# A change to a kernel

A Trainium2 kernel in raw Bass. Each change is traced through the code before it is run; then its result is given, and at the end why.

## The inputs

The reference program's inputs, by name, type and shape:

~~~text
L0_attn_x: float32 [4, 1024, 128]
L0_attn_in_proj_w: float32 [512, 128]
L0_attn_in_proj_b: float32 [512]
L0_attn_conv_w: float32 [256, 1, 4]
L0_attn_conv_b: float32 [256]
L0_attn_x_proj_w: float32 [33, 256]
L0_attn_x_proj_b: float32 [33]
L0_attn_A_log: float32 [256, 16]
L0_attn_D: float32 [256]
L0_attn_out_proj_w: float32 [128, 256]
L0_attn_out_proj_b: float32 [128]
L0_attn_ln_gamma: float32 [128]
L0_attn_ln_beta: float32 [128]
L0_ffn_w_gate: float32 [352, 128]
L0_ffn_w_up: float32 [352, 128]
L0_ffn_w_down: float32 [128, 352]
~~~

## The kernel

This version passes the check below. Parts that the changes do not touch are left out, as marked.

~~~python
from contextlib import ExitStack
import concourse.bass as bass
from concourse import mybir
ALU = mybir.AluOpType
ACT = mybir.ActivationFunctionType
AX_X = mybir.AxisListType.X
F32 = mybir.dt.float32
I32 = mybir.dt.int32
P = 128
LN_EPS = 1e-5
FP4_BLOCK = 16
FP4_MAGIC = 0.75 * 2.0**23
TIE_DOWN = 1.0 - 2.0**-22
def mamba_fp4_ffn_kernel(
    nc: bass.Bass,
    x: bass.AP,
    in_proj_w: bass.AP,
    in_proj_b: bass.AP,
    conv_w: bass.AP,
    conv_b: bass.AP,
    x_proj_w: bass.AP,
    x_proj_b: bass.AP,
# ... lines 23 to 32 left out
):
    BATCH, SEQ, DM = x.shape
    DI = conv_w.shape[0]
    TAPS = conv_w.shape[2]
    N = A_log.shape[1]
    FF = w_gate.shape[0]
    HALF = SEQ // 2
    CH = HALF // P
    BLKS = DI // P
    DD = P // N
    QG = 4
    NT = P // DD
    IG = NT // QG
    FC = (FF + P - 1) // P
    FPAD = FC * P
    FREM = FF - (FC - 1) * P
    QF = FF // FP4_BLOCK
    assert DM == P and HALF == 512 and BLKS == 2 and N * DD == P and NT == QG * IG == 16
    assert FF % FP4_BLOCK == 0 and FC == 3 and DM % FP4_BLOCK == 0 and FREM % 32 == 0
    HALVES = 2 * BATCH
    FRONT, SCAN, GATE, EPI1, EPI2, EPI3, FRONT_Z = range(7)
    def parts_of(s):
        return tuple(0 <= s - lag < HALVES for lag in (0, 2, 3, 4, 5, 6, 1))
    SEGMENTS = []
# ... lines 57 to 61 left out
    DA_RING = 4
    DA_AHEAD = 2
    DBX_RING = 4
    DVE_TILES, POOL_TILES = 12, 4
    assert DBX_RING == QG and DVE_TILES + POOL_TILES == NT and POOL_TILES == IG
    H_RING = 2 * QG
    x_halves = x.rearrange("b (h c p) m -> p (b h) c m", p=P, c=CH)
    out_halves = out.rearrange("b (h c p) m -> p (b h) c m", p=P, c=CH)
    with ExitStack() as ctx:
        def sb(name, shape, dt=F32):
            return ctx.enter_context(nc.sbuf_tensor(name, shape, dt))
        def sem(name):
            return ctx.enter_context(nc.semaphore(name))
        ident = sb("ident", [P, P])
# ... lines 76 to 78 left out
        minus_half = sb("minus_half", [P, CH])
# ... lines 80 to 85 left out
        down_wT = sb("down_wT", [P, FC, P])
# ... lines 87 to 114 left out
        res = sb("res", [P, HALF])
        x1_ring = sb("x1_ring", [P, 2, HALF])
        x1qT = sb("x1qT", [P, HALF])
        out_sb = sb("out_sb", [P, CH, P])
# ... lines 119 to 121 left out
        ff_c = sb("ff_c", [P, CH * FPAD])
        hidden_shifted = ff_c[:, 0:CH * FF].rearrange("p (c m) -> p c m", c=CH)
        hqT = ff_c[:, :].rearrange("p (c m) -> p c m", c=CH)
        res3 = ff_c[:, 0:HALF]
        x1b = proj
        stats = sb("stats", [P, 3, CH, 6])
        mv = sb("mv", [P, 3, CH, 2])
        var_eps = sb("var_eps", [P, 3, CH])
        rstd = sb("rstd", [P, 3, CH])
        minus_mean = sb("minus_mean", [P, CH])
        amax = sb("amax", [P, CH * QF])
        scale = sb("scale", [P, CH * QF])
        scale_x1 = sb("scale_x1", [P, CH * DM // FP4_BLOCK])
        inv = sb("inv", [P, CH * QF])
        dbx_ps = ctx.enter_context(nc.psum_tensor("dbx_ps", [P, 2, 512], F32))
        y_ps = ctx.enter_context(nc.psum_tensor("y_ps", [P, 2, 512], F32))
        front_ps = ctx.enter_context(nc.psum_tensor("front_ps", [P, 2, 512], F32))
        epi_ps = ctx.enter_context(nc.psum_tensor("epi_ps", [P, 2, 512], F32))
        in_w_raw = hs[:, 0, 0:512].rearrange("p (k c) -> p k c", k=4)
# ... lines 141 to 144 left out
        FW = 2 * FC * P
# ... lines 146 to 152 left out
        stored = sem("stored")
# ... lines 154 to 175 left out
        half_scanned = sem("half_scanned")
        scanned = sem("scanned")
        hc_ready = sem("hc_ready")
        summed = sem("summed")
        gated = sem("gated")
        epi1_filled = sem("epi1_filled")
        epi1_drained = sem("epi1_drained")
        res_ready = sem("res_ready")
        var_ready = [sem(f"var_ready{n}") for n in range(3)]
        rstd_chain = sem("rstd_chain")
        rstd_ready = [sem(f"rstd_ready{n}") for n in range(3)]
        epi1_chain = sem("epi1_chain")
        xb_ready = sem("xb_ready")
        scaled = sem("scaled")
        s_ready = sem("s_ready")
        normed = sem("normed")
        x1q_ready = sem("x1q_ready")
        silu_ready = sem("silu_ready")
        epi2_filled = sem("epi2_filled")
        epi2_drained = sem("epi2_drained")
        epi2_chain = sem("epi2_chain")
# ... lines 197 to 199 left out
        last_res_ready = sem("last_res_ready")
        out_ready = sem("out_ready")
        SET_COLUMNS, SET_DVE = 1, 13
        EPI1_LINKS, EPI2_LINKS = 13, 9
        FFW_LINKS = 10 * -(-(FW + FF) // (4 * P))
        def wait_apart(engine, signal, value, held):
            if isinstance(value, int):
                engine.wait_ge(signal, value)
                return
            engine.reg_mov(held, value)
            engine.wait_ge(set_dve, SET_DVE)
            engine.wait_ge(signal, held)
        def steps(engine, body, before_scan=None):
            for s0, s1, parts in SEGMENTS:
                if s0 == 2 and before_scan:
                    before_scan()
                if s1 == s0 + 1:
                    body(s0, parts)
                else:
                    with engine.Fori(s0, s1) as s:
                        body(s, parts)
        def half_at(f):
            return (f & 3) * HALF
        def batch_at(t):
            return (t & 2) * HALF
        def x1_of(e):
            return x1_ring[:, bass.ds(e & 1, 1), :].rearrange("p a t -> p (a t)")
        def gate_up_banks(c, spare):
            return front_ps if spare and c % 2 else epi_ps
        def to_blocks(b, like):
            if len(like.shape) == 4:
                b = b.rearrange("p (c g) -> p c g", c=like.shape[1])
            return b.unsqueeze(len(b.shape)).broadcast_to(list(like.shape))
        def times_x(engine, t, k):
            channel = 32 * (k % QG) + DD * (k // QG)
            v = x_tok[:, bass.ds((t & 2) * CH, 2 * CH), bass.ds((t & 1) * P + channel, DD)]
            b = Bdt_tok[:, bass.ds((t & 2) * CH, 2 * CH), :]
            return engine.tensor_tensor(dbx[:, k % DBX_RING, :, :].rearrange("p c (d n) -> p c d n", n=N),
                                        v.unsqueeze(3).broadcast_to([P, 2 * CH, DD, N]),
                                        b.unsqueeze(2).broadcast_to([P, 2 * CH, DD, N]), ALU.mult)
        block = ctx.enter_context(nc.Block())
        @block.sync
        def _(sp):
            def load_x_front(f):
                sp.dma_start(x_front[:, :, :],
                             x_halves[:, bass.ds(f, 1), :, :].rearrange("p a c m -> p (a c) m")).then_inc(x_loaded, 16)
            sp.dma_start(in_w_raw, in_proj_w.rearrange("(k p) m -> p k m", p=P)).then_inc(w_loaded, 16)
            load_x_front(0)
            sp.dma_start(rows_raw[0:32, :], A_log.rearrange("(t a) n -> t (a n)", a=DD)).then_inc(w_loaded, 16)
            sp.dma_start(rows_raw[32:36, :], in_proj_b.rearrange("(r c) -> r c", c=P)).then_inc(w_loaded, 16)
            sp.dma_start(rows_raw[36:38, :], conv_b.rearrange("(r c) -> r c", c=P)).then_inc(w_loaded, 16)
            sp.dma_start(rows_raw[38:40, :], D.rearrange("(r c) -> r c", c=P)).then_inc(w_loaded, 16)
            sp.dma_start(rows_raw[40:41, :], out_proj_b.rearrange("(r c) -> r c", c=P)).then_inc(w_loaded, 16)
            sp.dma_start(conv_taps[:, :, :], conv_w.rearrange("(k p) o t -> p k (o t)", p=P)).then_inc(w_loaded, 16)
            sp.dma_start(xproj_raw, x_proj_w).then_inc(w_loaded, 16)
            sp.dma_start(xproj_b[:, :], x_proj_b.rearrange("(n a) -> n a", a=1)).then_inc(w_loaded, 16)
            sp.dma_start(gb_raw[:, 0:P], ln_gamma.rearrange("(a n) -> a n", a=1)).then_inc(w_loaded, 16)
            sp.dma_start(gb_raw[:, P:2 * P], ln_beta.rearrange("(a n) -> a n", a=1)).then_inc(w_loaded, 16)
            sp.dma_start(out_w_raw, out_proj_w).then_inc(w_loaded, 16)
            full = (FC - 1) * P
            sp.wait_ge(ffw_pad, 1)
            for n, w in enumerate((w_gate, w_up)):
                at = n * FC * P
                sp.dma_start(ffw_raw[:, at:at + full].rearrange("p (c m) -> p c m", m=P),
                             w[0:full, :].rearrange("(c p) m -> p c m", p=P)).then_inc(ffw_loaded, 16)
                sp.dma_start(ffw_raw[0:FREM, at + full:at + FC * P], w[full:FF, :]).then_inc(ffw_loaded, 16)
            sp.dma_start(ffw_raw[:, FW:FW + FF], w_down).then_inc(ffw_loaded, 16)
            def next_front(s):
                sp.wait_ge(front_filled, 13 * s + 1)
                load_x_front(s + 1)
            def residual_in(e):
                sp.wait_ge(s_ready, e)
                sp.dma_start(x_epi[:, :].rearrange("p (c m) -> p c m", m=P),
                             x_halves[:, bass.ds(e, 1), :, :].rearrange("p a c m -> p (a c) m"))\
                    .then_inc(xe_loaded, 16)
            def store(e):
                sp.wait_ge(out_ready, e + 1)
                sp.dma_start(out_halves[:, bass.ds(e, 1), :, :].rearrange("p a c m -> p (a c) m"),
                             out_sb[:, :, :]).then_inc(stored, 16)
            with sp.Fori(0, 4) as s:
                next_front(s)
            with sp.Fori(4, 6) as s:
                residual_in(s - 4)
                next_front(s)
            residual_in(2)
            next_front(6)
            store(0)
            with sp.Fori(7, HALVES + 4) as s:
                residual_in(s - 4)
                store(s - 6)
            store(HALVES - 2)
            store(HALVES - 1)
            sp.wait_ge(stored, 16 * HALVES)
        @block.gpsimd
        def _(pool):
            G = nc.gpsimd
# ... lines 296 to 304 left out
            G.memset(sel_C[:, :], 0.0).then_inc(consts, 1)
            pool.wait_ge(consts, 7)
            G.affine_select(out=ident[:, :], in_=ident[:, :], compare_op=ALU.not_equal, fill=1.0, base=0,
                            pattern=[[-1, P]], channel_multiplier=1).then_inc(consts, 1)
# ... lines 309 to 311 left out
            G.affine_select(out=sel_sum[:, :, :], in_=sel_sum[:, :, :], compare_op=ALU.is_ge, fill=0.0, base=0,
                            pattern=[[N * DD, IG], [-N, 32]], channel_multiplier=1).then_inc(consts, 1)
            pool.wait_ge(consts, 10)
            G.affine_select(out=sel_sum[:, :, :], in_=sel_sum[:, :, :], compare_op=ALU.is_ge, fill=0.0, base=N - 1,
                            pattern=[[-N * DD, IG], [N, 32]], channel_multiplier=-1).then_inc(consts, 1)
            pool.wait_ge(set_dve, SET_DVE)
            def softplus(f, stage):
                if stage == 0:
                    wait_apart(pool, sp_ready, f + 1, held)
                    G.tensor_scalar(sp_low[:, :], sp_exp[:, :], 1.0, -1.0, ALU.add, ALU.add).then_inc(dt_chain, 1)
                    pool.wait_ge(dt_chain, 3 * f + 1)
                    G.tensor_tensor(sp_low[:, :], sp_exp[:, :], sp_low[:, :], ALU.subtract).then_inc(dt_chain, 1)
                    pool.wait_ge(dt_chain, 3 * f + 2)
                    G.tensor_tensor(sp_low[:, :], sp_log[:, :], sp_low[:, :], ALU.add).then_inc(dt_chain, 1)
                    pool.wait_ge(dt_chain, 3 * f + 3)
                    G.tensor_tensor(dt_tok[:, :], sp_max[:, :], sp_low[:, :], ALU.add).then_inc(dt_ready, 1)
                if stage == 1:
                    pool.wait_ge(dt_ready, f + 1)
                    G.tensor_tensor(dt_diag[:, :, :], ident[:, :].unsqueeze(1).broadcast_to([P, CH, P]),
                                    dt_tok[:, :].unsqueeze(2).broadcast_to([P, CH, P]), ALU.mult)\
                        .then_inc(diag_ready, 1)
                    wait_apart(pool, dt_ready, f + 1, held)
                    G.tensor_tensor(Bdt_tok[:, bass.ds((f & 3) * CH, CH), :], ssm_tok[:, :, 0:N],
                                    dt_tok[:, :].unsqueeze(2).broadcast_to([P, CH, N]), ALU.mult)\
                        .then_inc(Bdt_ready, 1)
            def tile_times_x(t, k):
                if k < DBX_RING:
                    wait_apart(pool, front_drained, 13 * (t & 14) + 23, held)
                    wait_apart(pool, Bdt_ready, (t & 14) + 2, held)
                else:
                    wait_apart(pool, dbx_placed, 32 * t + 2 * (k - DBX_RING + 1), held)
                times_x(G, t, k).then_inc(dbx_ready_pool, 1)
            def times_C(t, k):
                wait_apart(pool, scanned, DA_RING - 1 + 16 * t + k + 1, held)
                h = hs[:, k % H_RING, :]
                G.tensor_tensor(h, h, C_rep[:, bass.ds(batch_at(t), SEQ)], ALU.mult).then_inc(hc_ready, 1)
            def rsqrt(e, n):
                pool.wait_ge(var_ready[n], e + 1)
                G.tensor_tensor(rstd[:, n, :], var_eps[:, n, :], minus_half[:, :], ALU.pow)\
                    .then_inc(rstd_ready[n], 1)
            def rsqrt_and_shift(e):
                pool.wait_ge(var_ready[1], e + 1)
                G.tensor_tensor(rstd[:, 1, :], var_eps[:, 1, :], minus_half[:, :], ALU.pow)\
                    .then_inc(rstd_chain, 1)
                pool.wait_ge(rstd_chain, e + 1)
                G.tensor_tensor(minus_mean[:, :], minus_mean[:, :], rstd[:, 1, :], ALU.mult)\
                    .then_inc(rstd_ready[1], 1)
            def silu_times_up(e2):
                pool.wait_ge(silu_ready, e2 + 1)
                G.tensor_tensor(ff_a[:, :, 0:FF], ff_a[:, :, 0:FF], ff_b[:, :, 0:FF], ALU.mult)\
                    .then_inc(hidden_ready, 1)
            def x_plus_beta(e):
                wait_apart(pool, res_ready, e + 1, held)
                v = x_epi[:, :].rearrange("p (c m) -> p c m", m=P)
                G.tensor_tensor(v, v, gamma_beta[:, 1:2, :].broadcast_to([P, CH, P]), ALU.add)\
                    .then_inc(xb_ready, 1)
            def hidden_times_scale(e2):
                wait_apart(pool, epi2_chain, EPI2_LINKS * (e2 + 1), held)
                q = ff_a[:, :, 0:FF].rearrange("p c (g w) -> p c g w", w=FP4_BLOCK)
                G.tensor_tensor(ff_b[:, :, 0:FF].rearrange("p c (g w) -> p c g w", w=FP4_BLOCK), q,
                                to_blocks(scale[:, :], q), ALU.mult).then_inc(hq_ready, 1)
            def body(s, parts):
                f, t, e, e2, e3 = s, s - 2, s - 4, s - 5, s - 6
                for k in range(NT):
                    if parts[EPI3] and k == 1:
                        rsqrt(e3, 2)
                    if parts[EPI2] and parts[SCAN] and k == 4:
                        silu_times_up(e2)
                    if parts[EPI1] and k == 9:
                        rsqrt_and_shift(e)
                    if parts[SCAN] and k % QG == 0:
                        tile_times_x(t, k + QG - 1)
                    if parts[SCAN]:
                        times_C(t, k)
                    if parts[EPI1]:
                        if k == 6:
                            rsqrt(e, 0)
                            x_plus_beta(e)
                    if parts[EPI2] and parts[SCAN] and k == 9:
                        hidden_times_scale(e2)
                    if parts[FRONT]:
                        if k == 13:
                            softplus(f, 0)
                            softplus(f, 1)
            steps(pool, body)
        @block.scalar
        def _(act):
            A = nc.scalar
            held = act.alloc_register("held_act")
            act.reg_mov(held, 0)
            act.wait_ge(set_dve, SET_COLUMNS)
            A.activation(A_neg[:, :], columns[:, 0:32], ACT.Exp).then_inc(set_act, 1)
            act.wait_ge(set_act, 1)
            A.activation(A_neg[:, :], A_neg[:, :], ACT.Copy, scale=-1.0).then_inc(set_act, 1)
            act.wait_ge(set_act, 2)
            act.wait_ge(set_dve, SET_DVE)
            act.wait_ge(consts, 7)
            def in_b(n):
                return columns[:, 32 + n:33 + n]
            def filled(f, n):
                act.wait_ge(front_filled, 13 * f + n + 1)
                return front_ps[:, n % 2, :]
            def drain_xT(f):
                A.activation(xT[:, :], filled(f, 0), ACT.Copy).then_inc(front_drained, 1)
            def drain_main(f, n):
                A.activation(x_main[:, n, bass.ds((f & 1) * HALF + TAPS - 1, HALF)], filled(f, 1 + n),
                             ACT.Identity, bias=in_b(n)).then_inc(front_drained, 1)
            def drain_z(f, n):
                A.activation(gate_z[:, n, bass.ds(half_at(f), HALF)], filled(f, 10 + n), ACT.Identity,
                             bias=in_b(2 + n)).then_inc(front_drained, 1)
            def silu_conv(f):
                for n in range(BLKS):
                    A.activation(xc[:, n, :], filled(f, 3 + n), ACT.Silu, bias=columns[:, 36 + n:37 + n])\
                        .then_inc(front_drained, 1)
            def silu_z(f):
                wait_apart(act, front_drained, 13 * f + 12, held)
                z = gate_z[:, :, bass.ds(half_at(f), HALF)]
                A.activation(z, z, ACT.Silu).then_inc(z_ready, 1)
            def D_times_x(f, n):
                act.wait_ge(front_drained, 13 * f + 5)
                A.activation(Dx[:, n, bass.ds(half_at(f), HALF)], xc[:, n, :], ACT.Copy,
                             scale=columns[:, 38 + n:39 + n]).then_inc(dx_ready, 1)
            def drain_ssm(f):
                A.activation(ssm_rows[:, :], filled(f, 5)[0:2 * N + 1, :], ACT.Identity,
                             bias=xproj_b[:, 0:1]).then_inc(front_drained, 1)
            def drain_C(f):
                A.activation(C_rep[:, bass.ds(half_at(f), HALF)], filled(f, 6), ACT.Copy).then_inc(front_drained, 1)
            def drain_ssm_tok(f):
                act.wait_ge(Bdt_ready, f)
                A.activation(ssm_tok[:, :, :],
                             filled(f, 7).rearrange("p (c w) -> p c w", c=CH)[:, :, 0:2 * N + 1], ACT.Copy)\
                    .then_inc(front_drained, 1)
                act.wait_ge(front_drained, 13 * f + 8)
                z = ssm_tok[:, :, 2 * N]
                A.activation(sp_max[:, :], z, ACT.Relu).then_inc(sp_chain, 1)
                A.activation(sp_exp[:, :], z, ACT.Abs).then_inc(sp_chain, 1)
            def exp_dt(f):
                act.wait_ge(sp_chain, 3 * f + 2)
                A.activation(sp_exp[:, :], sp_exp[:, :], ACT.Exp, scale=-1.0).then_inc(sp_chain, 1)
            def log_dt(f):
                act.wait_ge(sp_chain, 3 * f + 3)
                A.activation(sp_log[:, :], sp_exp[:, :], ACT.Ln, bias=1.0).then_inc(sp_ready, 1)
            def drain_x_tok(f, j):
                A.activation(x_tok[:, bass.ds((f & 3) * CH + 2 * j, 2), :],
                             filled(f, 8 + j).rearrange("p (c m) -> p c m", c=2), ACT.Copy).then_inc(front_drained, 1)
            def drain_dt(f):
                A.activation(dt_rep[:, bass.ds(half_at(f), HALF)], filled(f, 12), ACT.Copy)\
                    .then_inc(front_drained, 1)
            def exp_dA(t, k):
                if k == 0:
                    act.wait_ge(front_drained, 13 * (t & 14) + 26)
                act.wait_ge(scanned, 16 * t + k)
                i, q = k // QG, k % QG
                A.activation(dA[:, k % DA_RING, :], dt_rep[:, bass.ds(batch_at(t), SEQ)], ACT.Exp,
                             scale=A_neg[:, bass.ds((t & 1) * NT + q * IG + i, 1)]).then_inc(dA_ready, 1)
            def epi1_bank(e, v):
                act.wait_ge(epi1_filled, 7 * e + v + 1)
                return epi_ps[:, 0, :]
            def drain_proj(e):
                A.activation(proj[:, :], epi1_bank(e, 0), ACT.Identity, bias=columns[:, 40:41])\
                    .then_inc(epi1_drained, 1)
            def drain_x1qT(e):
                A.activation(x1qT[:, :], epi1_bank(e, 2), ACT.Copy).then_inc(epi1_drained, 1)
            def drain_gate_up(e, c, spare):
                act.wait_ge(epi1_filled, 7 * e + c + 4)
                A.activation(ff_ab[:, :, c, 0:FF], gate_up_banks(c, spare)[:, :, 0:FF], ACT.Copy).then_inc(epi1_drained, 1)
            def silu_gate(e):
                act.wait_ge(epi1_drained, 6 * e + 6)
                A.activation(ff_a[:, :, 0:FF], ff_a[:, :, 0:FF], ACT.Silu).then_inc(silu_ready, 1)
            def normalise_x1(e):
                wait_apart(act, rstd_ready[1], e + 1, held)
                for c in range(CH):
                    last = A.activation(x1_of(e)[:, c * P:(c + 1) * P], res[:, c * P:(c + 1) * P], ACT.Identity,
                                        scale=rstd[:, 1, c:c + 1], bias=minus_mean[:, c:c + 1])
                last.then_inc(normed, 1)
            def drain_hqT(e2, c):
                act.wait_ge(epi2_filled, 5 * e2 + c + 1)
                A.activation(hqT[:, c, :], epi_ps[:, c % 2, 0:FPAD], ACT.Copy).then_inc(epi2_drained, 1)
            def body(s, parts):
                f, t, e, e2, e3 = s, s - 2, s - 4, s - 5, s - 6
                if parts[SCAN]:
                    for k in range(DA_AHEAD):
                        exp_dA(t, k)
                for k in range(NT):
# ... lines 496 to 503 left out
                        if k == 3:
                            silu_gate(e2)
                        if k == 12:
                            for c in range(CH):
                                drain_hqT(e2, c)
                    if parts[EPI1]:
                        if k == 4:
                            drain_proj(e)
                        if k == 10:
                            normalise_x1(e)
                    if parts[FRONT]:
                        if k == 1:
                            drain_xT(f)
                        if k == 2:
                            drain_main(f, 0)
                        if k == 4:
                            drain_main(f, 1)
                        if k == 9:
                            silu_conv(f)
                    if parts[FRONT_Z] and k == 9:
                        silu_z(s - 1)
                    if parts[FRONT]:
                        if k == 11:
                            drain_ssm(f)
                        if k == 12:
                            if parts[SCAN]:
                                act.wait_ge(hc_ready, 16 * t)
                            drain_C(f)
                            drain_ssm_tok(f)
                            exp_dt(f)
                            log_dt(f)
                        if k == 13:
                            if parts[GATE]:
                                act.wait_ge(gated, t)
                            D_times_x(f, 0)
                            drain_x_tok(f, 0)
                        if k == 14:
                            D_times_x(f, 1)
                            drain_x_tok(f, 1)
                        if k == 15:
                            if parts[EPI1]:
                                act.wait_ge(epi1_filled, 7 * e + 1)
                            drain_z(f, 0)
                            drain_z(f, 1)
                            drain_dt(f)
                    if parts[EPI1] and k == 15:
                        drain_x1qT(e)
            steps(act, body, lambda: act.wait_ge(ffw_pe, 1))
        @block.vector
        def _(dve):
            V = nc.vector
            held = dve.alloc_register("held_dve")
            dve.reg_mov(held, 0)
            done = [0]
            def put(ins):
                done[0] += 1
                ins.then_inc(set_dve, 1)
            def put_all():
                dve.wait_ge(set_dve, done[0])
            dve.sem_inc(scanned, DA_RING - 1)
            dve.wait_ge(set_pe, 2)
# ... lines 565 to 580 left out
            def amax_of(blocks, n):
                return V.tensor_reduce(amax[:, 0:n], blocks, AX_X, ALU.max, apply_absolute_value=True)
            def scale_of(to, n):
                return V.tensor_scalar(to[:, 0:n], amax[:, 0:n], 1.0 / 6.0, 1e-12, ALU.mult, ALU.max)
            def exponent_of(b, v):
                return V.tensor_scalar(b.bitcast(I32), v.bitcast(I32), 0x7F800000, None, ALU.bitwise_and)
            def step_of(b):
                return V.tensor_scalar(b, b, FP4_MAGIC, FP4_MAGIC, ALU.mult, ALU.max)
            def block_scales(link, blocks, n):
                link(amax_of(blocks, n))
                link(scale_of(scale, n))
                link(V.reciprocal(inv[:, 0:n], scale[:, 0:n]))
                link(V.tensor_scalar(inv[:, 0:n], inv[:, 0:n], TIE_DOWN, None, ALU.mult))
            def quantise_ffn_weights():
                n = [0]
                def link(ins):
                    n[0] += 1
                    ins.then_inc(ffw_dve, 1)
                    dve.wait_ge(ffw_dve, n[0])
# ... lines 600 to 615 left out
            def place_ffn_weights():
                dve.wait_ge(ffw_pe, 1)
                V.tensor_copy(ffn_wT[:, 0:FF], epi_ps[:, 0, 0:FF]).then_inc(ffw_ready, 1)
                V.tensor_copy(ffn_wT[:, FF:2 * FF], epi_ps[:, 1, 0:FF]).then_inc(ffw_ready, 1)
                V.tensor_copy(down_wT[:, 0:FC - 1, :],
                              y_ps[:, 0, 0:(FC - 1) * P].rearrange("p (c m) -> p c m", m=P)).then_inc(ffw_ready, 1)
                V.tensor_copy(down_wT[0:FREM, FC - 1, :], y_ps[0:FREM, 1, 0:P]).then_inc(ffw_ready, 1)
            def tile_times_x(t, k):
                if k == 0:
                    dve.wait_ge(Bdt_ready, (t & 14) + 2)
                    dve.wait_ge(front_drained, 13 * (t & 14) + 23)
                if k >= DBX_RING:
                    dve.wait_ge(dbx_placed, 32 * t + 2 * (k - DBX_RING + 1))
                times_x(V, t, k).then_inc(dbx_ready, 1)
            def scan(t, k, n):
# ... lines 631 to 638 left out
                else:
                    dve.wait_ge(half_scanned, 16 * t + k + 1)
                    V.tensor_tensor_scan(h[:, at], dA[:, k % DA_RING, at], dbx_ps[:, n, :], h[:, 511:512],
                                         ALU.mult, ALU.add).then_inc(scanned, 1)
            def gate(t):
                dve.wait_ge(summed, IG * t + IG + 1)
                dve.wait_ge(z_ready, (t & 14) + 2)
                z = gate_z[:, bass.ds(t & 1, 1), bass.ds(batch_at(t), SEQ)].rearrange("p a t -> p (a t)")
                V.tensor_tensor(z, y_ps[:, :, :].rearrange("p a t -> p (a t)"), z, ALU.mult).then_inc(gated, 1)
            epi1_done, epi2_done = [0], [0]
            def after_epi1(e):
                dve.wait_ge(epi1_chain, EPI1_LINKS * e + epi1_done[0])
            def after_epi2(e2):
                dve.wait_ge(epi2_chain, EPI2_LINKS * e2 + epi2_done[0])
            def done_epi1(ins):
                epi1_done[0] += 1
                ins.then_inc(epi1_chain, 1)
            def done_epi2(ins):
                epi2_done[0] += 1
                ins.then_inc(epi2_chain, 1)
            def token_stats(n, r):
                for c in range(CH):
                    last = V.bn_stats(stats[:, n, c, :], r[:, c * P:(c + 1) * P])
                return last
            def token_moments(n):
                for c in range(CH):
                    last = V.bn_aggr(mv[:, n, c, :], stats[:, n, c, :])
                return last
            def variance(n):
                if n == 1:
                    V.tensor_scalar(minus_mean[:, :], mv[:, n, :, 0], -1.0, None, ALU.mult)
                V.tensor_scalar(var_eps[:, n, :], mv[:, n, :, 1], LN_EPS, None, ALU.add).then_inc(var_ready[n], 1)
            def normalise(e, n, r, to):
                dve.wait_ge(rstd_ready[n], e + 1)
                for c in range(CH):
                    last = V.tensor_scalar(to[:, c * P:(c + 1) * P], r[:, c * P:(c + 1) * P], mv[:, n, c, 0:1],
                                           rstd[:, n, c:c + 1], ALU.subtract, ALU.mult)
                return last
            out_flat = out_sb[:, :, :].rearrange("p c m -> p (c m)")
            res_blocks = res[:, :].rearrange("p (g w) -> p g w", w=FP4_BLOCK)
            proj_blocks = proj[:, :].rearrange("p (g w) -> p g w", w=FP4_BLOCK)
            X1_BLOCKS = CH * DM // FP4_BLOCK
            ff_h = ff_a[:, :, 0:FF]
            ff_m = ff_b[:, :, 0:FF]
            ff_blocks = ff_h.rearrange("p c (g w) -> p c g w", w=FP4_BLOCK)
            def epi1_stage(e, at):
                x1 = x1_of(e)
                x1_blocks = x1.rearrange("p (g w) -> p g w", w=FP4_BLOCK)
                if at == 5.2:
                    dve.wait_ge(epi1_filled, 7 * e + 2)
                    dve.wait_ge(xe_loaded, 16 * e + 16)
                    V.tensor_tensor(res[:, :], epi_ps[:, 0, :], x_epi[:, :], ALU.add).then_inc(res_ready, 1)
                if at == 6.0:
                    dve.wait_ge(res_ready, e + 1)
                    done_epi1(token_stats(0, res))
                if at == 6.1:
                    wait_apart(dve, epi1_chain, EPI1_LINKS * e + epi1_done[0], held)
                    done_epi1(token_moments(0))
                if at == 6.2:
# ... lines 698 to 704 left out
                if at == 8.0:
                    dve.wait_ge(scaled, e + 1)
                    dve.wait_ge(rstd_ready[0], e + 1)
                    dve.wait_ge(xb_ready, e + 1)
                    for c in range(CH):
# ... lines 710 to 716 left out
                if at == 8.2:
                    wait_apart(dve, epi1_chain, EPI1_LINKS * e + epi1_done[0], held)
                    done_epi1(token_moments(1))
                if at == 9.0:
# ... lines 721 to 753 left out
            def epi2_stage(e2, scanning, at):
                if at == 4.0 and not scanning:
                    dve.wait_ge(silu_ready, e2 + 1)
                    V.tensor_tensor(ff_h, ff_h, ff_m, ALU.mult).then_inc(hidden_ready, 1)
                if at == 9.0 and not scanning:
                    after_epi2(e2)
                    V.tensor_tensor(ff_m.rearrange("p c (g w) -> p c g w", w=FP4_BLOCK), ff_blocks,
                                    to_blocks(scale[:, :], ff_blocks), ALU.mult).then_inc(hq_ready, 1)
                if at == 6.0:
                    dve.wait_ge(hidden_ready, e2 + 1)
# ... lines 764 to 774 left out
                    after_epi2(e2)
                    done_epi2(V.tensor_tensor(ff_blocks, ff_blocks, to_blocks(inv[:, :], ff_blocks), ALU.mult))
                if at == 7.1:
                    after_epi2(e2)
                    done_epi2(exponent_of(ff_m, ff_h))
                if at == 7.2:
                    after_epi2(e2)
                    done_epi2(step_of(ff_m))
                if at == 8.0:
                    after_epi2(e2)
                    done_epi2(V.tensor_tensor(hidden_shifted, ff_h, ff_m, ALU.add))
                if at == 8.1:
                    after_epi2(e2)
                    done_epi2(V.tensor_tensor(ff_h, hidden_shifted, ff_m, ALU.subtract))
                if at == 15.2:
                    dve.wait_ge(epi2_filled, 5 * e2 + 5)
                    V.tensor_tensor(res3, epi_ps[:, 1, :], x1_of(e2), ALU.add).then_inc(last_res_ready, 1)
            def epi3_stage(e3, at):
                if at == 0.0:
                    dve.wait_ge(last_res_ready, e3 + 1)
                    token_stats(2, res3).then_inc(epi3_chain, 1)
                if at == 0.2:
                    wait_apart(dve, epi3_chain, 2 * e3 + 1, held)
                    token_moments(2).then_inc(epi3_chain, 1)
                if at == 1.0:
                    dve.wait_ge(epi3_chain, 2 * e3 + 2)
                    variance(2)
                if at == 3.0:
                    dve.wait_ge(stored, 16 * e3)
                    normalise(e3, 2, res3, out_flat).then_inc(out_ready, 1)
            def epilogue(e, e2, e3, parts, at):
                if parts[EPI3]:
                    epi3_stage(e3, at)
                if parts[EPI2]:
                    epi2_stage(e2, parts[SCAN], at)
                if parts[EPI1]:
                    epi1_stage(e, at)
            def body(s, parts):
                t, e, e2, e3 = s - 2, s - 4, s - 5, s - 6
                epi1_done[0] = epi2_done[0] = 0
                if parts[SCAN]:
                    tile_times_x(t, 0)
                    tile_times_x(t, 1)
                for k in range(NT):
                    epilogue(e, e2, e3, parts, k)
                    if parts[SCAN]:
                        scan(t, k, 0)
                    epilogue(e, e2, e3, parts, k + 0.1)
                    if parts[SCAN]:
                        if k + 2 < NT and k % QG != 1:
                            tile_times_x(t, k + 2)
                        scan(t, k, 1)
                    if parts[GATE] and k == 1:
                        gate(t - 1)
                    epilogue(e, e2, e3, parts, k + 0.2)
                assert epi1_done[0] in (0, EPI1_LINKS) and epi2_done[0] in (0, EPI2_LINKS), (epi1_done, epi2_done)
# ... lines 831 to 833 left out
        def _(pe):
            T = nc.tensor
# ... lines 836 to 847 left out
            last.then_inc(set_pe, 1)
            T.matmul(y_ps[:, 0, 128:384], ones_row[:, :], gb_raw[:, :], start=True, stop=True).then_inc(set_pe, 1)
            pe.wait_ge(set_dve, SET_DVE)
            pe.wait_ge(consts, 11)
# ... lines 852 to 864 left out
            def front_bank(f, n):
                pe.wait_ge(front_drained, 13 * f + max(n - 1, 0))
                return front_ps[:, n % 2, :]
            def x_transposed(f):
                pe.wait_ge(x_loaded, 16 * f + 16)
                to = front_bank(f, 0)
                for c in range(CH):
                    last = T.transpose(to[:, c * P:(c + 1) * P], x_front[:, c, :], ident[:, :])
                last.then_inc(front_filled, 1)
            def in_proj(f, n, m):
                to = front_bank(f, n)
                if n == 1:
                    pe.wait_ge(front_drained, 13 * f + 1)
                T.matmul(to, in_wT[:, m * P:(m + 1) * P], xT[:, :], start=True, stop=True).then_inc(front_filled, 1)
            def conv(f, n, m, tap):
                to = front_bank(f, n) if tap == 0 else front_ps[:, n % 2, :]
                ins = T.matmul(to, conv_diag[:, m, tap, :], x_main[:, m, bass.ds((f & 1) * HALF + tap, HALF)],
                               start=(tap == 0), stop=(tap == TAPS - 1))
                if tap == TAPS - 1:
                    ins.then_inc(front_filled, 1)
            def x_proj(f, m):
                if m == 0:
                    pe.wait_ge(front_drained, 13 * f + 5)
                ins = T.matmul(front_ps[0:2 * N + 1, 1, :], xproj_T[:, m, :], xc[:, m, :], start=(m == 0),
                               stop=(m == BLKS - 1))
                if m == BLKS - 1:
                    ins.then_inc(front_filled, 1)
            def spread_C(f):
                to = front_bank(f, 6)
                pe.wait_ge(front_drained, 13 * f + 6)
                T.matmul(to, sel_C[:, :], ssm_rows[:, :], start=True, stop=True).then_inc(front_filled, 1)
            def ssm_to_tokens(f):
                to = front_bank(f, 7)
                for c in range(CH):
                    last = T.matmul(to[:, c * P:c * P + 2 * N + 1], ssm_rows[:, c * P:(c + 1) * P],
                                    ident[0:2 * N + 1, 0:2 * N + 1], start=True, stop=True)
                last.then_inc(front_filled, 1)
            def xc_transposed(f, j):
                to = front_bank(f, 8 + j)
                for c in range(2):
                    for m in range(BLKS):
                        last = T.transpose(to[:, (c * BLKS + m) * P:(c * BLKS + m + 1) * P],
                                           xc[:, m, (2 * j + c) * P:(2 * j + c + 1) * P], ident[:, :])
                last.then_inc(front_filled, 1)
            def spread_dt(f):
                to = front_bank(f, 12)
                pe.wait_ge(diag_ready, f + 1)
                T.matmul(to, ones[:, :], dt_diag[:, :, :].rearrange("p c m -> p (c m)"), start=True, stop=True)\
                    .then_inc(front_filled, 1)
# ... lines 914 to 926 left out
            def start_y(t, n):
                if n == 0:
                    pe.wait_ge(gated, t)
                    pe.wait_ge(dx_ready, 2 * (t & 14) + 4)
                v = Dx[:, bass.ds(t & 1, 1), bass.ds(batch_at(t) + n * 512, 512)]
                T.matmul(y_ps[:, n, :], ident[:, :], v.rearrange("p a t -> p (a t)"),
                         start=True, stop=False, skip_group_check=True)
            def sum_states(t, i, n):
                if n == 0:
                    pe.wait_ge(hc_ready, 16 * t + QG * (i + 1))
                for q in range(QG):
                    last = T.matmul(y_ps[32 * q:32 * q + 32, n, :], sel_sum[:, i, :],
                                    hs[:, (QG * i + q) % H_RING, n * 512:(n + 1) * 512],
                                    start=False, stop=(i == IG - 1), skip_group_check=True,
                                    tile_position=(0, 32 * q))
                if n == 1:
                    last.then_inc(summed, 1)
            def out_proj(e, m):
                if m == 0:
                    pe.wait_ge(epi1_drained, 6 * e)
                    pe.wait_ge(gated, (e & 14) + 2)
                ins = T.matmul(epi_ps[:, 0, :], out_wT[:, m, :], gate_z[:, m, bass.ds(half_at(e), HALF)],
                               start=(m == 0), stop=(m == BLKS - 1))
                if m == BLKS - 1:
                    ins.then_inc(epi1_filled, 1)
            def to_tokens(e):
                pe.wait_ge(epi1_drained, 6 * e + 1)
                for c in range(CH):
                    last = T.transpose(epi_ps[:, 0, c * P:(c + 1) * P], proj[:, c * P:(c + 1) * P], ident[:, :])
                last.then_inc(epi1_filled, 1)
            def x1q_transposed(e):
                pe.wait_ge(x1q_ready, e + 1)
                for c in range(CH):
                    last = T.transpose(epi_ps[:, 0, c * P:(c + 1) * P], proj[:, c * P:(c + 1) * P], ident[:, :])
                last.then_inc(epi1_filled, 1)
            def gate_up(e, c, spare):
                if c == 0:
                    pe.wait_ge(last_res_ready, e)
                if spare and c == 1:
                    pe.wait_ge(front_drained, 13 * HALVES)
# ... lines 967 to 974 left out
            def hq_transposed(e2, c, e, epi1):
                if c == 0:
                    pe.wait_ge(hq_ready, e2 + 1)
                    if epi1:
                        pe.wait_ge(res_ready, e + 1)
                if c == 1:
                    pe.wait_ge(last_res_ready, e2)
                if c >= 2:
                    pe.wait_ge(epi2_drained, 4 * e2 + c - 1)
                for j in range(FC):
                    last = T.transpose(epi_ps[:, c % 2, j * P:(j + 1) * P], ff_b[:, c, j * P:(j + 1) * P], ident[:, :])
                last.then_inc(epi2_filled, 1)
            def down(e2, part):
                if part == 0:
                    pe.wait_ge(epi2_drained, 4 * e2 + 4)
                for c in (2 * part, 2 * part + 1):
                    for j in range(FC):
                        last = T.matmul(epi_ps[:, 1, c * P:(c + 1) * P], hqT[:, c, j * P:(j + 1) * P],
                                        down_wT[:, j, :], start=(j == 0), stop=(j == FC - 1))
                if part == 1:
                    last.then_inc(epi2_filled, 1)
            def front(f, at):
                if at == 0:
                    x_transposed(f)
                if at == 1.5:
                    in_proj(f, 1, 0)
                if at == 4:
                    in_proj(f, 2, 1)
                if at == 5.5:
                    conv(f, 3, 0, 0)
                if at in (7, 7.5, 8):
                    conv(f, 3, 0, int(2 * at) - 13)
                if at in (8.5, 9, 9.5):
                    conv(f, 4, 1, int(2 * at) - 17)
                if at == 9.5:
                    conv(f, 4, 1, 3)
                if at in (10.5, 11):
                    x_proj(f, int(2 * at) - 21)
                if at == 12:
                    spread_C(f)
                if at == 12.5:
                    ssm_to_tokens(f)
                if at in (13, 14):
                    xc_transposed(f, at - 13)
                if at == 14.5:
                    in_proj(f, 10, 2)
                if at == 15.5:
                    in_proj(f, 11, 3)
                    spread_dt(f)
            def epilogue_1(e, e2, epi2, at):
                if at in (3.5, 4):
                    out_proj(e, int(2 * at) - 7)
                if at == 5.5:
                    to_tokens(e)
                if at == 15.5:
                    if epi2:
                        pe.wait_ge(epi2_drained, 4 * e2 + 4)
                    x1q_transposed(e)
            def epilogue_2(e2, e, epi1, spare, at):
                if at in (0.5, 1):
                    gate_up(e2, int(2 * at) - 1, spare)
                if at in (2, 2.5):
                    gate_up(e2, int(2 * at) - 2, spare)
                if at in (12, 12.5):
                    hq_transposed(e2, int(4 * at) - 48, e, epi1)
                    hq_transposed(e2, int(4 * at) - 47, e, epi1)
                if at == 13.5:
                    down(e2, 0)
                if at == 15:
                    down(e2, 1)
            def body(s, parts):
                f, t, e, e2, e3 = s, s - 2, s - 4, s - 5, s - 6
                for k in range(NT):
                    for n in range(2):
                        at = k + n / 2 if n else k
                        if parts[SCAN]:
                            place_dbx(t, k, n)
                        if parts[GATE] and k == 1:
                            sum_states(t - 1, IG - 1, n)
                        if parts[EPI2]:
                            epilogue_2(e2, e, parts[EPI1], not parts[FRONT], at)
                        if parts[EPI1]:
                            epilogue_1(e, e2, parts[EPI2], at)
                        if parts[SCAN]:
                            if at in (4.5, 5):
                                start_y(t, int(2 * at) - 9)
                            if k >= 6 and k % QG == 2:
                                sum_states(t, k // QG - 1, n)
                        if parts[FRONT]:
                            front(f, at)
            steps(pe, body, place_ffn_weights)
_INS = ['L0_attn_x', 'L0_attn_in_proj_w', 'L0_attn_in_proj_b', 'L0_attn_conv_w', 'L0_attn_conv_b',
# ... lines 1067 to 1069 left out
def kernel(**inputs):
# ... lines 1071 to 1076 left out
    for name in _INS:
        a = _np.ascontiguousarray(inputs[name])
        arrays[f"in_{name}_dram"] = a
        args.append(nc.dram_tensor(f"in_{name}_dram", a.shape, _mybir.dt.from_np(a.dtype), kind="ExternalInput").ap())
    shape = tuple(inputs['L0_attn_x'].shape)
    args.append(nc.dram_tensor("out_0_dram", shape, _mybir.dt.float32, kind="ExternalOutput").ap())
# ... lines 1083 to 1086 left out
~~~

## The check

Each version is built for the chip and then run in the instruction-level simulator with its race detector on. The run must end, and the outputs must be finite and agree with the reference within bounds. A version can fail by a data race, a semaphore race, a deadlock, NaN or inf, wrong values, a read of memory that it has not written, or a refusal by the build. The simulator fills memory that was never written with NaN and refuses most reads of bytes that still belong to an earlier tile.

## Change 1, to the kernel above

~~~diff
--- before.py
+++ after.py
@@ -128,7 +128,7 @@
         mv = sb("mv", [P, 3, CH, 2])
         var_eps = sb("var_eps", [P, 3, CH])
         rstd = sb("rstd", [P, 3, CH])
-        minus_mean = sb("minus_mean", [P, CH])
+        minus_mean = sb("minus_mean", [P, 2, CH])
         amax = sb("amax", [P, CH * QF])
         scale = sb("scale", [P, CH * QF])
         scale_x1 = sb("scale_x1", [P, CH * DM // FP4_BLOCK])
@@ -182,7 +182,7 @@
         epi1_drained = sem("epi1_drained")
         res_ready = sem("res_ready")
         var_ready = [sem(f"var_ready{n}") for n in range(3)]
-        rstd_chain = sem("rstd_chain")
+        rstd_chain = [None, sem("rstd_chain1"), sem("rstd_chain2")]
         rstd_ready = [sem(f"rstd_ready{n}") for n in range(3)]
         epi1_chain = sem("epi1_chain")
         xb_ready = sem("xb_ready")
@@ -211,7 +211,7 @@
             engine.wait_ge(signal, held)
         def steps(engine, body, before_scan=None):
             for s0, s1, parts in SEGMENTS:
-                if s0 == 2 and before_scan:
+                if s0 == 1 and before_scan:
                     before_scan()
                 if s1 == s0 + 1:
                     body(s0, parts)
@@ -349,13 +349,13 @@
                 pool.wait_ge(var_ready[n], e + 1)
                 G.tensor_tensor(rstd[:, n, :], var_eps[:, n, :], minus_half[:, :], ALU.pow)\
                     .then_inc(rstd_ready[n], 1)
-            def rsqrt_and_shift(e):
-                pool.wait_ge(var_ready[1], e + 1)
-                G.tensor_tensor(rstd[:, 1, :], var_eps[:, 1, :], minus_half[:, :], ALU.pow)\
-                    .then_inc(rstd_chain, 1)
-                pool.wait_ge(rstd_chain, e + 1)
-                G.tensor_tensor(minus_mean[:, :], minus_mean[:, :], rstd[:, 1, :], ALU.mult)\
-                    .then_inc(rstd_ready[1], 1)
+            def rsqrt_and_shift(e, n):
+                pool.wait_ge(var_ready[n], e + 1)
+                G.tensor_tensor(rstd[:, n, :], var_eps[:, n, :], minus_half[:, :], ALU.pow)\
+                    .then_inc(rstd_chain[n], 1)
+                pool.wait_ge(rstd_chain[n], e + 1)
+                G.tensor_tensor(minus_mean[:, n - 1, :], minus_mean[:, n - 1, :], rstd[:, n, :], ALU.mult)\
+                    .then_inc(rstd_ready[n], 1)
             def silu_times_up(e2):
                 pool.wait_ge(silu_ready, e2 + 1)
                 G.tensor_tensor(ff_a[:, :, 0:FF], ff_a[:, :, 0:FF], ff_b[:, :, 0:FF], ALU.mult)\
@@ -374,11 +374,11 @@
                 f, t, e, e2, e3 = s, s - 2, s - 4, s - 5, s - 6
                 for k in range(NT):
                     if parts[EPI3] and k == 1:
-                        rsqrt(e3, 2)
+                        rsqrt_and_shift(e3, 2)
                     if parts[EPI2] and parts[SCAN] and k == 4:
                         silu_times_up(e2)
                     if parts[EPI1] and k == 9:
-                        rsqrt_and_shift(e)
+                        rsqrt_and_shift(e, 1)
                     if parts[SCAN] and k % QG == 0:
                         tile_times_x(t, k + QG - 1)
                     if parts[SCAN]:
@@ -478,12 +478,15 @@
             def silu_gate(e):
                 act.wait_ge(epi1_drained, 6 * e + 6)
                 A.activation(ff_a[:, :, 0:FF], ff_a[:, :, 0:FF], ACT.Silu).then_inc(silu_ready, 1)
-            def normalise_x1(e):
-                wait_apart(act, rstd_ready[1], e + 1, held)
+            def normalise(e, n, r, to, done):
+                wait_apart(act, rstd_ready[n], e + 1, held)
                 for c in range(CH):
-                    last = A.activation(x1_of(e)[:, c * P:(c + 1) * P], res[:, c * P:(c + 1) * P], ACT.Identity,
-                                        scale=rstd[:, 1, c:c + 1], bias=minus_mean[:, c:c + 1])
-                last.then_inc(normed, 1)
+                    last = A.activation(to[:, c * P:(c + 1) * P], r[:, c * P:(c + 1) * P], ACT.Identity,
+                                        scale=rstd[:, n, c:c + 1], bias=minus_mean[:, n - 1, c:c + 1])
+                last.then_inc(done, 1)
+            def drain_last(e2):
+                act.wait_ge(epi2_filled, 5 * e2 + 5)
+                A.activation(res3, epi_ps[:, 1, :], ACT.Copy).then_inc(last_res_ready, 1)
             def drain_hqT(e2, c):
                 act.wait_ge(epi2_filled, 5 * e2 + c + 1)
                 A.activation(hqT[:, c, :], epi_ps[:, c % 2, 0:FPAD], ACT.Copy).then_inc(epi2_drained, 1)
@@ -510,7 +513,7 @@
                         if k == 4:
                             drain_proj(e)
                         if k == 10:
-                            normalise_x1(e)
+                            normalise(e, 1, res, x1_of(e), normed)
                     if parts[FRONT]:
                         if k == 1:
                             drain_xT(f)
@@ -548,6 +551,11 @@
                             drain_dt(f)
                     if parts[EPI1] and k == 15:
                         drain_x1qT(e)
+                    if parts[EPI2] and k == 15:
+                        drain_last(e2)
+                    if parts[EPI3] and k == 4:
+                        act.wait_ge(stored, 16 * e3)
+                        normalise(e3, 2, res3, out_sb[:, :, :].rearrange("p c m -> p (c m)"), out_ready)
             steps(act, body, lambda: act.wait_ge(ffw_pe, 1))
         @block.vector
         def _(dve):
@@ -665,16 +673,9 @@
                     last = V.bn_aggr(mv[:, n, c, :], stats[:, n, c, :])
                 return last
             def variance(n):
-                if n == 1:
-                    V.tensor_scalar(minus_mean[:, :], mv[:, n, :, 0], -1.0, None, ALU.mult)
+                if n > 0:
+                    V.tensor_scalar(minus_mean[:, n - 1, :], mv[:, n, :, 0], -1.0, None, ALU.mult)
                 V.tensor_scalar(var_eps[:, n, :], mv[:, n, :, 1], LN_EPS, None, ALU.add).then_inc(var_ready[n], 1)
-            def normalise(e, n, r, to):
-                dve.wait_ge(rstd_ready[n], e + 1)
-                for c in range(CH):
-                    last = V.tensor_scalar(to[:, c * P:(c + 1) * P], r[:, c * P:(c + 1) * P], mv[:, n, c, 0:1],
-                                           rstd[:, n, c:c + 1], ALU.subtract, ALU.mult)
-                return last
-            out_flat = out_sb[:, :, :].rearrange("p c m -> p (c m)")
             res_blocks = res[:, :].rearrange("p (g w) -> p g w", w=FP4_BLOCK)
             proj_blocks = proj[:, :].rearrange("p (g w) -> p g w", w=FP4_BLOCK)
             X1_BLOCKS = CH * DM // FP4_BLOCK
@@ -786,9 +787,6 @@
                 if at == 8.1:
                     after_epi2(e2)
                     done_epi2(V.tensor_tensor(ff_h, hidden_shifted, ff_m, ALU.subtract))
-                if at == 15.2:
-                    dve.wait_ge(epi2_filled, 5 * e2 + 5)
-                    V.tensor_tensor(res3, epi_ps[:, 1, :], x1_of(e2), ALU.add).then_inc(last_res_ready, 1)
             def epi3_stage(e3, at):
                 if at == 0.0:
                     dve.wait_ge(last_res_ready, e3 + 1)
@@ -799,9 +797,6 @@
                 if at == 1.0:
                     dve.wait_ge(epi3_chain, 2 * e3 + 2)
                     variance(2)
-                if at == 3.0:
-                    dve.wait_ge(stored, 16 * e3)
-                    normalise(e3, 2, res3, out_flat).then_inc(out_ready, 1)
             def epilogue(e, e2, e3, parts, at):
                 if parts[EPI3]:
                     epi3_stage(e3, at)
@@ -987,10 +982,11 @@
             def down(e2, part):
                 if part == 0:
                     pe.wait_ge(epi2_drained, 4 * e2 + 4)
+                    T.matmul(epi_ps[:, 1, :], ident[:, :], x1_of(e2), start=True, stop=False, skip_group_check=True)
                 for c in (2 * part, 2 * part + 1):
                     for j in range(FC):
                         last = T.matmul(epi_ps[:, 1, c * P:(c + 1) * P], hqT[:, c, j * P:(j + 1) * P],
-                                        down_wT[:, j, :], start=(j == 0), stop=(j == FC - 1))
+                                        down_wT[:, j, :], start=False, stop=(j == FC - 1), skip_group_check=True)
                 if part == 1:
                     last.then_inc(epi2_filled, 1)
             def front(f, at):
~~~

### Trace

1. Hunks in order.
 - `minus_mean` grows to [P, 2, CH].
 - `rstd_chain` becomes two semaphores, for n = 1 and 2.
 - `steps` calls `before_scan` at `s0 == 1`, not 2.
 - Pool: `rsqrt_and_shift(e, n)` also serves EPI3 at k == 1, on `rstd[:, 2]` and `minus_mean[:, 1]`.
 - ACT: general `normalise`; new `drain_last` (PSUM `epi_ps` bank 1 to `res3`, increments `last_res_ready`). The body calls EPI1 `normalise` at k == 10, `drain_last` at k == 15, and `normalise(e3, 2, res3, out_sb, out_ready)` at k == 4.
 - DVE: `variance` writes `minus_mean` for n = 1, 2; `normalise`, the 15.2 residual add and the 3.0 stage go.
 - PE: `down` opens bank 1 with `ident` times `x1_of(e2)`, and all later matmuls use start=False.

2. Early call of `before_scan`. `parts_of(0)` has FRONT only and `parts_of(1)` adds FRONT_Z, so a segment starting at 1 is expected; the lines building SEGMENTS are left out. PE would place the FFN weights after step 0. ACT's `ffw_pe` wait then follows ACT step 0, which supplies all the drains that PE step 0 needs. PE's weights depend on `ffw_loaded` and on DVE, and SP issues those loads before `next_front(0)`. No printed cycle appears. The bodies that quantise and place on PE are partly left out.

3. `minus_mean` and `rstd_chain`. For e = 0, `rstd_chain[2]` is raised once, and the wait is for 1; for e = 7, eight raises and a wait for 8. Each semaphore has one producer and one consumer on Pool. DVE writes `minus_mean[:, 1]`, then `var_eps[:, 2]` carries `var_ready[2]`. Pool multiplies and raises `rstd_ready[2]`, for which ACT waits before reading. The next `variance(2)` comes after DVE waits for `last_res_ready` e3+1, raised by an ACT `drain_last` later in ACT's strict FIFO than the previous normalise. That reuse is ordered.

4. Operands. ACT scale `rstd[:, 2, c:c+1]` and bias `minus_mean[:, 1, c:c+1]` are [P, 1] SBUF columns. `epi_ps[:, 1, :]` is an fp32 bank that ACT may read. The identity matmul writes 512 fp32 columns, one bank. `x1_of` is defined in the outer scope and seen by PE. All legal.

5. Accumulation in bank 1. The identity matmul with start=True clears bank 1 over all four quadrants and sets every bit. `down(e2, 0)` at 13.5 and `down(e2, 1)` at 15 then add. Does another start land in bank 1 between them? `hq_transposed` ends at 12.5, `x1q_transposed` at 15.5 uses bank 0, `out_proj` and `to_tokens` use bank 0, and front work uses `front_ps`. None does. For c = 0, columns 0:128 receive x1 plus three products, which is the intended sum. The PSUM rules of the Trainium skill allow exactly this: bits cleared once, then set, then added onto.

6. x1 operand. ACT wrote `x1_of(e2)` a step earlier at k == 10, and `epi2_drained` 4*e2+4 comes from later ACT instructions, so PE sees it. The slot is rewritten for e2+2 in the next step, after ACT's `drain_last(e2)` waited `epi2_filled` 5*e2+5. Ordered.

7. Bank 1 reuse. `gate_up` c == 0 waits `last_res_ready` e and `hq_transposed` c == 1 waits e2. Now ACT raises this once its read is done. For e2 = 0 both need 0, for e2 = 1 both need 1. Closed for the printed waits. `drain_last` writing `res3` over `hqT` also follows the last `down` matmul.

8. Waits removed from DVE. The 3.0 stage waited `rstd_ready[2]` and `stored`, both now on ACT. `store(e3-1)` stands earlier in SP's stream than what step s needs, so `stored` >= 16*e3 is reachable. No cycle: the `last_res_ready` raise at ACT k == 15 follows PE 15.5, which depends on DVE's `x1q_ready`, and DVE needs the new value only in the next step.

9. Readers of `res3`. `res3 = ff_c[:, 0:HALF]` and `hidden_shifted = ff_c[:, 0:CH * FF]` share bytes: CH = 4 and FF exceeds 256, so columns 0 to 511 are all covered. DVE writes `hidden_shifted` at 8.0 in the same step in which EPI3 reads `res3`. Before, the last reader was DVE itself at 3.0. Now it is ACT at the end of k == 4. What makes DVE 8.0 wait for those ACT reads?

10. Scanning step, such as s = 6. DVE reaches 8.0 after `scan(t, 7, ...)`, which needs the `dA` tile made by `exp_dA(t, 7)`. With DA_AHEAD = 2 that would sit at ACT k == 5, behind the k == 4 normalise. The deciding lines are left out, but tile 7 is likely to give the order by accident.

11. Non-scanning step s = HALVES+4: e2 = HALVES-1, e3 = HALVES-2, EPI1 and SCAN off. ACT runs the gate/up drains, then `silu_gate(e2)` at k == 3 raising `silu_ready`, then at k == 4 waits `stored` and `rstd_ready[2]` and reads `res3` four times, raising `out_ready`. DVE waits `silu_ready` e2+1 at 4.0, an increment issued before the normalise, then raises `hidden_ready` itself. At 6.0 and after it waits only `hidden_ready` and `epi2_chain`, both DVE's own. At 8.0 it runs `V.tensor_tensor(hidden_shifted, ff_h, ff_m, ALU.add)` with `after_epi2(e2)`. Nothing printed waits for `out_ready` on DVE.

12. Could another path close it? Pool in this step does `rsqrt_and_shift(e3, 2)`, which precedes ACT's read. PE issues `hq_transposed` only at 12. SP's store waits `out_ready` but signals only `stored`, for which DVE no longer waits. The left-out `epi2_stage` lines served code where DVE was the reader, and the diff adds no wait there. In s = HALVES+2, 5.2's `epi1_filled` 7e+2 rests on `drain_proj(e)` at k == 4, still ahead of the normalise in ACT's queue. The write-after-read has no order.

13. Weighing. PSUM accumulation, banks, semaphore counts and the x1 ring hold. The fault met is ACT reading `res3` while DVE may overwrite it through `hidden_shifted` in the drain steps; a race detector judges the missing order, whatever the actual timing. The forecast is a data race on `ff_c`.

Verdict before the run: it fails with a data race (chance of passing: 9 in 100).

### Result

The version failed with a data race.

~~~text
RaceCondition: Single-core race (core 0)
WRITE(ff_c) without proper synchronization with prior op READ(ff_c) which is Activation instruction #399, but this WRITE is only synchronized with Activation instructions through #398.
Prior Instruction I-1857 : ACT Activation wait:S[rstd_ready2]>=5 out=[dt.float32@out_sb_set:[[512, 128], [1, 128]]] in=[dt.float32@ff_c_set:[[1536, 128], [1, 128]], dt.float32@minus_mean_set+4:[[8, 128], [1, 1]], dt.float32@rstd_set+8:[[12, 128], [1, 1]], 0] func=ActivationFunctionType.Identity 
Current Instruction I-3714 : DVE TensorTensor wait:S[epi2_chain]>=52 out=[dt.float32@ff_c_set:[[1536, 128], [1, 1408]]] in=[dt.float32@ff_ab_set:[[3072, 128], [384, 4], [1, 352]], dt.float32@ff_ab_set+1536:[[3072, 128], [384, 4], [1, 352]]] op=AluOpType.add  update:S[epi2_chain]++1
~~~

## Trying a fix

Step 9 found it: #399 is `normalise` reading `res3` (`rstd_ready2` >= 5, so e3 = 4, s = 10); `epi2_chain` >= 52 is DVE's 8.0 write for e2 = 5, non-scanning. That write must wait for `out_ready` at e3 + 1 = e2, raised by the fourth ACT read.

~~~diff
--- before.py
+++ after.py
@@ -783,4 +783,5 @@
                     done_epi2(step_of(ff_m))
                 if at == 8.0:
+                    dve.wait_ge(out_ready, e2)
                     after_epi2(e2)
                     done_epi2(V.tensor_tensor(hidden_shifted, ff_h, ff_m, ALU.add))
~~~

ACT's queue is FIFO, so `out_ready` at e2 follows all four reads of `res3`; for e2 = 0 the wait asks for 0. The reads need only `rstd_ready[2]`, earlier stores and ACT work before them, none of which printed lines make depend on DVE's 8.0, so no cycle appears. One producer raises the semaphore. The left-out lines could still hide a second race in the last drain steps, but a pass is much likelier. Chance of passing: 88 in 100.

The patched version passed the check.

The run confirms that `dve.wait_ge(out_ready, e2)` removes the reported race and brings no deadlock; the patched version was not run on a chip. The patch cures the fault: the add now follows all four reads. It gives up the freedom of DVE's add at 8.0, and of the DVE work behind it, to run ahead of ACT's normalise. No run tested the change's other hunks alone.

## Why change 1 failed

The rule is the check's: a write must be synchronised with the prior read of the same bytes. Before the change, the last read, at 3.0, was DVE's own and stood ahead of the DVE instructions whose `epi2_chain` increments `after_epi2(e2)` waits for before the add at 8.0. The Trainium skill's architecture page calls unsynchronised access to the same memory a real hazard. A chip could therefore normalise overwritten data, if ACT is held back, for example by its `stored` wait (not run).

The trace in hindsight. The forecast was right. Steps 9, 11 and 12 decided it. Step 11 traced s = HALVES+4 = 12, while the message shows s = 10, the HALVES+2 case of step 12; SP's `next_front(6)` loads half 7, so HALVES = 8.

Step 8 is false in one place: "`last_res_ready` raise at ACT k == 15 follows PE 15.5". That holds only while `parts[EPI1]` puts `drain_x1qT(e)` before `drain_last`. At s = 12 there is no EPI1, and the raise needs `epi2_filled` from `down` at 15. The absence of a cycle stands.

Step 10 rested on left-out ACT and `scan` lines. That the first report falls in s = 10, after scanning steps 6 to 9, agrees with its guess of an accidental order. Step 2 also rested on left-out lines; the patched version's pass shows that the early `before_scan` call brings no deadlock.

To carry over. When the last read of a buffer moves to another engine, find every later write of the same bytes, aliases included, and check that it is ordered after the new reader's reads, by a direct wait or through a chain of waits, especially in the drain steps where the scan's waits are gone.
